# A change to a kernel

A Trainium2 kernel in raw Bass. Each change is traced through the code before it is run; then its result is given, and at the end why.

## The inputs

From the reference program:

~~~python
kernel_name = 'mk_macaron_d1_jaxref_r8_3f3598'
~~~

The reference program's inputs, by name, type and shape:

~~~text
L0_attn_x: float32 [2, 1024, 128]
L0_attn_q_w1: float32 [128, 128]
L0_attn_q_b1: float32 [128]
L0_attn_q_w2: float32 [128, 128]
L0_attn_q_b2: float32 [128]
L0_attn_k_w1: float32 [128, 128]
L0_attn_k_b1: float32 [128]
L0_attn_k_w2: float32 [128, 128]
L0_attn_k_b2: float32 [128]
L0_attn_v_w: float32 [128, 128]
L0_attn_v_b: float32 [128]
L0_attn_g_w: float32 [128, 128]
L0_attn_g_b: float32 [128]
L0_attn_p_w: float32 [128, 128]
L0_attn_p_b: float32 [128]
L0_ffn_cn_w1: float32 [128, 128]
L0_ffn_cn_b1: float32 [128]
L0_ffn_cn_w2: float32 [128, 64]
L0_ffn_cn_b2: float32 [64]
L0_ffn_cn_w3: float32 [64, 32]
L0_ffn_cn_b3: float32 [32]
L0_ffn_cn_w4: float32 [32, 1]
L0_ffn_cn_b4: float32 [1]
L0_ffn_gc_w1: float32 [128, 64]
L0_ffn_gc_b1: float32 [64]
L0_ffn_gc_w2: float32 [64, 32]
L0_ffn_gc_b2: float32 [32]
L0_ffn_gc_w3: float32 [32, 1]
L0_ffn_gc_b3: float32 [1]
L0_ffn_adaptive_range: float32 [1]
~~~

## The kernel

This version passes the check below.

~~~python
import concourse.bass as bass
import concourse.mybir as mybir
from concourse.alu_op_type import AluOpType as ALU
from contextlib import ExitStack
B, N, D, H = 2, 1024, 128, 16
HD = D // H
SLOTS = B * N // D
T = N // SLOTS
GROUPS, GS = 4, SLOTS // 4
GW = GS * D
CYCLES = 3
ITEMS = CYCLES * GROUPS
SCALE = HD ** -0.5
EPS = 1e-5
EXP_TOP = 2.0 ** 60
BASE_COUPLING = 0.1
EARLY = dict(ident=(0, 128), w1=(128, 256), w1t=(256, 384), vec=(384, 400), sel=(400, 402))
NET = dict(w2=(0, 64), w3=(64, 128), w4=(128, 132), gc1=(132, 196), gc2=(196, 228), gc3=(228, 229))
ATT = dict(q1=(0, 128), k1=(128, 256), v=(256, 384), g=(384, 512), q2=(512, 640), k2=(640, 768),
           p=(768, 896), mask=(896, 1024), ones=(1024, 1152))
VEC = dict(b1=0, b2=1, b3=2, q1=3, k1=4, v=5, b4=6, gc1=7, gc2=8, gc3=9, range=10)
ROWS = dict(g=0, q2=1, k2=2, p=3)
def width(table):
    return max(end for _, end in table.values())
def build(nc, x, early, net, att, rows, out):
    f32, bf16 = mybir.dt.float32, mybir.dt.bfloat16
    ACT = mybir.ActivationFunctionType
    scratch = nc.dram_tensor("x_mid_scratch", (B * N, D), f32).ap()
    with ExitStack() as ctx:
        def sb(name, shape, dt=f32):
            return ctx.enter_context(nc.sbuf_tensor(name, shape, dt))
        def sem(name):
            return ctx.enter_context(nc.semaphore(name))
        early_sb = sb("early_sb", [128, width(EARLY)])
        net_sb = sb("net_sb", [128, width(NET)])
        att_sb = sb("att_sb", [128, width(ATT)])
        rows_sb = sb("rows_sb", [3, 4 * D])
        def E(name):
            return early_sb[:, EARLY[name][0]:EARLY[name][1]]
        def W(name, parts=128):
            return net_sb[0:parts, NET[name][0]:NET[name][1]]
        def A(name):
            return att_sb[:, ATT[name][0]:ATT[name][1]]
        def vec(name, parts=128):
            at = EARLY["vec"][0] + VEC[name]
            return early_sb[0:parts, at:at + 1]
        ident = E("ident")
        derived = sb("derived", [128, 4])
        half_b4, half_gb3, range_07, range_03 = (derived[:, i:i + 1] for i in range(4))
        minus_half = sb("minus_half", [128, GS])
        ones_bf = sb("ones_bf", [128, 128], bf16)
        row_rest = sb("row_rest", [3, 4 * D])
        row_hi = sb("row_hi", [3, 4 * D], bf16)
        row_mid = sb("row_mid", [3, 4 * D], bf16)
        row_lo = sb("row_lo", [3, 4 * D], bf16)
        row_pick = sb("row_pick", [3, 4 * D])
        row_part = sb("row_part", [3, 4 * D])
        bias_rows = sb("bias_rows", [128, 4 * D], bf16)
        x_in = sb("x_in", [128, SLOTS, D])
        x_mid = sb("x_mid", [128, SLOTS, D])
        x_att = sb("x_att", [128, SLOTS, D])
        x_out = sb("x_out", [128, SLOTS, D])
        ln = sb("ln", [128, SLOTS, D])
        tln = sb("tln", [128, SLOTS, D])
        lnT = sb("lnT", [128, SLOTS * D])
        pq = sb("pq", [128, SLOTS, 2, D])
        pre = sb("pre", [128, SLOTS, D])
        rot = sb("rot", [128, SLOTS, D])
        token_sum = sb("token_sum", [128, 2, GROUPS, B])
        stats = sb("stats", [128, 3 * GROUPS, GS, 6])
        moments = sb("moments", [128, 3 * GROUPS, GS, 2])
        small = sb("small", [128, 3 * GROUPS, 4, GS])
        h1 = sb("h1", [128, 2, GW])
        h2 = sb("h2", [128, 2, GW // 2])
        h3 = sb("h3", [128, 2, GW // 4])
        tf = sb("tf", [128, 2 * ITEMS, GS])
        coef = sb("coef", [128, 2 * GROUPS, 16, GS])
        gf = sb("gf", [128, 2, 8])
        g2x = sb("g2x", [32, 2, 128])
        alpha = sb("alpha", [128, 2])
        h1q = sb("h1q", [128, B, SLOTS, T])
        h1k = sb("h1k", [128, B, SLOTS, T])
        vT = sb("vT", [128, B, SLOTS, T])
        gate = sb("gate", [128, SLOTS, D])
        qk = sb("qk", [128, 8, GS, D])
        am = sb("am", [128, B, D])
        ai = sb("ai", [128, B, D])
        zr = sb("zr", [128, B, D])
        zi = sb("zi", [128, B, D])
        mix = sb("mix", [128, B, D])
        og = sb("og", [128, H, SLOTS, HD])
        ogT = sb("ogT", [128, H, D])
        bank = [ctx.enter_context(nc.psum_tensor(f"bank{i}", [128, 512], f32)) for i in range(8)]
        trans_ps = bank[0:2]
        pq_ps = bank[2:4]
        l2_ps, l3_ps, l4_ps, gf_ps = bank[4:8]
        x_loaded = [sem(f"x_loaded{g}") for g in range(GROUPS)]
        early_loaded, net_loaded, att_loaded, rows_loaded = (
            sem(n) for n in ("early_loaded", "net_loaded", "att_loaded", "rows_loaded"))
        x_mid_stored, x_att_loaded, out_stored = (sem(n) for n in ("x_mid_stored", "x_att_loaded", "out_stored"))
        consts_ready, signs_ready, bias_rows_ready, pool_step, dve_step = (
            sem(n) for n in ("consts_ready", "signs_ready", "bias_rows_ready", "pool_step", "dve_step"))
        stats_ready, moments_ready, rstd_ready, ln_ready, tln_ready = (
            sem(n) for n in ("stats_ready", "moments_ready", "rstd_ready", "ln_ready", "tln_ready"))
        trans_done, trans_read, pq_done, pq_read = (
            sem(n) for n in ("trans_done", "trans_read", "pq_done", "pq_read"))
        coupling_ready, rot_ready, finish_coef_ready, twisted_ready = (
            sem(n) for n in ("coupling_ready", "rot_ready", "finish_coef_ready", "twisted_ready"))
        pre_ready, l2_done, gelu2_done, l3_done, gelu3_done, l4_done, tanh_done = (
            sem(n) for n in ("pre_ready", "l2_done", "gelu2_done", "l3_done", "gelu3_done", "l4_done", "tanh_done"))
        gf_pe, gf_act, x_mid_ready, x_out_ready = (sem(n) for n in ("gf_pe", "gf_act", "x_mid_ready", "x_out_ready"))
        proj1_done, proj1_read, qk_done, exp_done, clamp_done, log_done, soft_done = (
            sem(n) for n in ("proj1_done", "proj1_read", "qk_done", "exp_done", "clamp_done", "log_done",
                             "soft_done"))
        a_done, am_ready, zsum_done, mix_ready, mixed_done, og_ready, proj_done, x_att_ready = (
            sem(n) for n in ("a_done", "am_ready", "zsum_done", "mix_ready", "mixed_done", "og_ready",
                             "proj_done", "x_att_ready"))
        def use_ln(f, g):
            return 24 * f + (0, 1, 3, 5)[g]
        def use_pre(f, s):
            return 24 * f + ((2, 4, 6, 7)[s] if s < GROUPS else GROUPS + s)
        def use_ln_att(g):
            return 16 + g
        def use_og(hg):
            return 20 + hg
        LN_SRC = [x_in, x_mid, x_att]
        def group(t, g):
            return t[:, GS * g:GS * g + GS]
        block = ctx.enter_context(nc.Block())
        @block.sync
        def _(sp):
            x_v = x.rearrange("(p s) f -> p s f", p=128)
            for g in range(GROUPS):
                sp.dma_start(group(x_in, g), x_v[:, GS * g:GS * g + GS, :]).then_inc(x_loaded[g], 16)
            sp.dma_start(rows_sb[:, :], rows).then_inc(rows_loaded, 16)
            sp.dma_start(att_sb[:, :], att).then_inc(att_loaded, 16)
            s_v = scratch.rearrange("(p s) f -> p s f", p=128)
            for g in range(GROUPS):
                sp.wait_ge(x_mid_ready, g + 1)
                sp.dma_start(s_v[:, GS * g:GS * g + GS, :], group(x_mid, g)).then_inc(x_mid_stored, 16)
            sp.wait_ge(x_mid_stored, 16 * GROUPS)
            for b in range(B):
                sp.dma_start(x_att[T * b:T * b + T, :, :],
                             scratch[N * b:N * b + N, :].rearrange("(h t) f -> t h f", t=T)
                             ).then_inc(x_att_loaded, 16)
            for g in range(GROUPS):
                sp.wait_ge(x_out_ready, g + 1)
                for b in range(B):
                    dst = out[N * b + GS * T * g:N * b + GS * T * (g + 1), :].rearrange("(h t) f -> t h f", t=T)
                    sp.dma_start(dst, x_out[T * b:T * b + T, GS * g:GS * g + GS, :]).then_inc(out_stored, 16)
            sp.wait_ge(out_stored, 16 * GROUPS * B)
        @block.gpsimd
        def _(pool):
            steps = [0]
            def then(ins):
                steps[0] += 1
                ins.then_inc(pool_step, 1)
                pool.wait_ge(pool_step, steps[0])
            def rstd(n, apply):
                mv, o = moments[:, n], small[:, n]
                pool.wait_ge(moments_ready, n + 1)
                nc.gpsimd.tensor_scalar(o[:, 0], mv[:, :, 0], -1.0, 0.0, ALU.mult, ALU.add)
                then(nc.gpsimd.tensor_scalar(o[:, 1], mv[:, :, 1], 1.0, EPS, ALU.mult, ALU.add))
                then(nc.gpsimd.tensor_tensor(o[:, 2], o[:, 1], minus_half[:, :], ALU.pow))
                ins = nc.gpsimd.tensor_tensor(o[:, 3], o[:, 2], o[:, 0], ALU.mult)
                ins.then_inc(rstd_ready, 1)
                if apply:
                    pool.wait_ge(rstd_ready, n + 1)
                    layer, g = divmod(n, GROUPS)
                    for j in range(GS):
                        last = nc.gpsimd.tensor_scalar(ln[:, GS * g + j], LN_SRC[layer][:, GS * g + j],
                                                       o[:, 2, j:j + 1], o[:, 3, j:j + 1], ALU.mult, ALU.add)
                    last.then_inc(ln_ready, 1)
            def rotate(f, g):
                pool.wait_ge(coupling_ready, ITEMS * f + g + 1)
                for j in range(GS):
                    at = GS * g + j
                    last = nc.gpsimd.tensor_scalar(rot[:, at], pq[:, at, 0], coef[:, GROUPS * f + g, 0, j:j + 1],
                                                   -1.0, ALU.mult, ALU.mult)
                then(last)
                nc.gpsimd.tensor_tensor(group(rot, g), group(rot, g), group(pq, g)[:, :, 1],
                                        ALU.add).then_inc(rot_ready, 1)
            def scale_twisted(f, g):
                pool.wait_ge(tln_ready, GROUPS * f + g + 1)
                pool.wait_ge(finish_coef_ready, GROUPS * f + g + 1)
                for j in range(GS):
                    t = tln[:, GS * g + j]
                    last = nc.gpsimd.tensor_scalar(t, t, coef[:, GROUPS * f + g, 12, j:j + 1], 0.0,
                                                   ALU.mult, ALU.add)
                last.then_inc(twisted_ready, 1)
            nc.gpsimd.memset(minus_half[:, :], -0.5)
            nc.gpsimd.memset(ones_bf[:, :], 1.0)
            then(nc.gpsimd.memset(bias_rows[:, :], 0.0))
            rstd(0, apply=False)
            pool.wait_ge(early_loaded, 16)
            pool.wait_ge(rstd_ready, 1)
            for p in (0, 96):
                m = early_sb[p:p + 32, EARLY["w1t"][0]:EARLY["w1t"][1]]
                ins = nc.gpsimd.tensor_scalar(m, m, -1.0, 0.0, ALU.mult, ALU.add)
                ins.then_inc(signs_ready, 1)
            pool.wait_ge(signs_ready, 2)
            nc.gpsimd.tensor_scalar(half_b4, vec("b4"), 0.5, 0.0, ALU.mult, ALU.add)
            nc.gpsimd.tensor_scalar(half_gb3, vec("gc3"), 0.5, 0.0, ALU.mult, ALU.add)
            nc.gpsimd.tensor_scalar(range_07, vec("range"), 0.7, 0.0, ALU.mult, ALU.add)
            nc.gpsimd.tensor_scalar(range_03, vec("range"), 0.3, 0.0, ALU.mult, ALU.add).then_inc(consts_ready, 1)
            for g in range(1, GROUPS):
                rstd(g, apply=False)
            pool.wait_ge(rows_loaded, 16)
            then(nc.gpsimd.tensor_copy(row_hi[:, :], rows_sb[:, :]))
            then(nc.gpsimd.tensor_tensor(row_rest[:, :], rows_sb[:, :], row_hi[:, :], ALU.subtract))
            then(nc.gpsimd.tensor_copy(row_mid[:, :], row_rest[:, :]))
            then(nc.gpsimd.tensor_tensor(row_rest[:, :], row_rest[:, :], row_mid[:, :], ALU.subtract))
            then(nc.gpsimd.tensor_scalar(row_pick[:, :], row_hi[:, :], ident[0:3, 0:1], 0.0, ALU.mult, ALU.add))
            then(nc.gpsimd.tensor_scalar(row_part[:, :], row_mid[:, :], ident[0:3, 1:2], 0.0, ALU.mult, ALU.add))
            then(nc.gpsimd.tensor_tensor(row_pick[:, :], row_pick[:, :], row_part[:, :], ALU.add))
            then(nc.gpsimd.tensor_scalar(row_part[:, :], row_rest[:, :], ident[0:3, 2:3], 0.0, ALU.mult, ALU.add))
            nc.gpsimd.tensor_tensor(bias_rows[0:3, :], row_pick[:, :], row_part[:, :],
                                    ALU.add).then_inc(bias_rows_ready, 1)
            pool.wait_ge(bias_rows_ready, 1)
            for g in range(GROUPS):
                rotate(0, g)
            for g in range(GROUPS):
                scale_twisted(0, g)
                if g >= 1:
                    rstd(GROUPS + g - 1, apply=True)
            rstd(2 * GROUPS - 1, apply=True)
            for g in range(GROUPS):
                rstd(2 * GROUPS + g, apply=True)
            for g in range(GROUPS):
                rotate(1, g)
            for g in range(GROUPS):
                scale_twisted(1, g)
        @block.scalar
        def _(act):
            act.dma_start(early_sb[:, :], early).then_inc(early_loaded, 16)
            act.dma_start(net_sb[:, :], net).then_inc(net_loaded, 16)
            nc.scalar.preload_act_table_set("gelu_and_others")
            def take_transposed(use, dst, func=ACT.Identity, bias=0.0):
                act.wait_ge(trans_done, use + 1)
                nc.scalar.activation(dst, trans_ps[use % 2][:, :], func, bias=bias).then_inc(trans_read, 1)
            def gelu1(f, s):
                n = ITEMS * f + s
                if n >= 2:
                    act.wait_ge(l2_done, n - 1)
                take_transposed(use_pre(f, s), h1[:, n % 2], ACT.Gelu, vec("b1"))
            def gelu2(f, s):
                n = ITEMS * f + s
                act.wait_ge(l2_done, n + 1)
                if n >= 2:
                    act.wait_ge(l3_done, n - 1)
                nc.scalar.activation(h2[:, n % 2], l2_ps[:, 0:GW // 2], ACT.Gelu,
                                     bias=vec("b2")).then_inc(gelu2_done, 1)
            def gelu3(f, s):
                n = ITEMS * f + s
                act.wait_ge(l3_done, n + 1)
                if n >= 2:
                    act.wait_ge(l4_done, n - 1)
                nc.scalar.activation(h3[:, n % 2], l3_ps[:, 0:GW // 4], ACT.Gelu,
                                     bias=vec("b3")).then_inc(gelu3_done, 1)
            def tanh(f, s):
                n = ITEMS * f + s
                act.wait_ge(l4_done, n + 1)
                nc.scalar.activation(tf[:, n], l4_ps[:, 0:GS], ACT.Tanh, bias=half_b4, scale=0.5
                                     ).then_inc(tanh_done, 1)
            def take_ln(f, g):
                act.wait_ge(trans_done, use_ln(f, g) + 1)
                for b in range(B):
                    src = trans_ps[use_ln(f, g) % 2][:, :].rearrange("p (s b t) -> p b s t", s=GS, b=B)[:, b]
                    dst = lnT[:, GW * g:GW * g + GW].rearrange("p (s b t) -> p b s t", s=GS, b=B)[:, b]
                    last = nc.scalar.activation(dst, src, ACT.Identity, accum_out=token_sum[:, f, g, b:b + 1])
                last.then_inc(trans_read, 1)
            def take_pq(f, g):
                for half in range(2):
                    act.wait_ge(pq_done, 2 * (GROUPS * f + g) + half + 1)
                    at = GS * g + 2 * half
                    nc.scalar.activation(pq[:, at:at + 2].rearrange("p s k e -> p (s k e)"), pq_ps[half][:, :],
                                         ACT.Identity).then_inc(pq_read, 1)
            def twist(f, g):
                src = group(ln, g).rearrange("p s (q e) -> p s q e", q=4)
                dst = group(tln, g).rearrange("p s (q e) -> p s q e", q=4)
                nc.scalar.activation(dst[:, :, 0:4:3], src[:, :, 2:0:-1], ACT.Identity)
                nc.scalar.activation(dst[:, :, 1:3], src[:, :, 3::-3], ACT.Identity,
                                     scale=-1.0).then_inc(tln_ready, 1)
            def context_step(f, k):
                act.wait_ge(gf_pe, 3 * f + k + 1)
                if k == 0:
                    ins = nc.scalar.activation(gf[0:64, f, 2:4], gf_ps[0:64, 8:10], ACT.Gelu, bias=vec("gc1", 64),
                                               scale=1.0 / N)
                elif k == 1:
                    wide = gf_ps[0:32, 16:18].unsqueeze(2).to_broadcast([32, B, T])
                    ins = nc.scalar.activation(g2x[:, f, :].rearrange("p (b t) -> p b t", b=B), wide, ACT.Gelu,
                                               bias=vec("gc2", 32))
                else:
                    ins = nc.scalar.activation(gf[:, f, 6:7], gf_ps[:, 24:25], ACT.Tanh, bias=half_gb3, scale=0.5)
                ins.then_inc(gf_act, 1)
            def ffn(f):
                take_ln(f, 0)
                take_ln(f, 1)
                take_pq(f, 0)
                for k in range(ITEMS + 2):
                    if 1 <= k < ITEMS + 1:
                        gelu2(f, k - 1)
                    if k < ITEMS:
                        gelu1(f, k)
                    if k in (2, 3):
                        context_step(f, 2 * (k - 2))
                    if k >= 2:
                        tanh(f, k - 2)
                    if 1 <= k < ITEMS + 1:
                        gelu3(f, k - 1)
                    if k + 2 < GROUPS:
                        take_ln(f, k + 2)
                    if k + 1 < GROUPS:
                        take_pq(f, k + 1)
                    if k == 2:
                        context_step(f, 1)
                    if GROUPS <= k < 2 * GROUPS:
                        twist(f, k - GROUPS)
            act.wait_ge(early_loaded, 16)
            act.wait_ge(consts_ready, 1)
            ffn(0)
            for g in range(GROUPS):
                take_transposed(use_ln_att(g), lnT[:, GW * g:GW * g + GW])
                for i, (dst, bias) in enumerate(((h1q, vec("q1")), (h1k, vec("k1")), (vT, vec("v")), (gate, 0.0))):
                    act.wait_ge(proj1_done, 4 * g + i + 1)
                    if i == 3:
                        d, src = group(dst, g).rearrange("p s e -> p (s e)"), bank[2 + i][:, :]
                    else:
                        d = dst[:, :, GS * g:GS * g + GS, :].rearrange("p b s t -> p s b t")
                        src = bank[2 + i][:, :].rearrange("p (s b t) -> p s b t", s=GS, b=B)
                    nc.scalar.activation(d, src, ACT.Gelu, bias=bias).then_inc(proj1_read, 1)
            nc.scalar.preload_act_table_set("natural_log_exp_and_others")
            for n in range(8 + 2):
                if n < 8:
                    act.wait_ge(qk_done, n + 1)
                    e = qk[:, n].rearrange("p s e -> p (s e)")
                    nc.scalar.activation(e, bank[2 + n % 4][:, :], ACT.Exp).then_inc(exp_done, 1)
                if n >= 2:
                    act.wait_ge(clamp_done, n - 1)
                    e = qk[:, n - 2].rearrange("p s e -> p (s e)")
                    nc.scalar.activation(e, e, ACT.Ln, bias=1.0).then_inc(log_done, 1)
            nc.scalar.preload_act_table_set("gelu_and_others")
            for hg in range(GROUPS):
                take_transposed(use_og(hg), group(ogT, hg).rearrange("p h e -> p (h e)"))
            ffn(1)
        @block.vector
        def _(dve):
            steps = [0]
            def then(ins):
                steps[0] += 1
                ins.then_inc(dve_step, 1)
                dve.wait_ge(dve_step, steps[0])
            def bn_stats(n):
                layer, g = divmod(n, GROUPS)
                if layer == 0:
                    dve.wait_ge(x_loaded[g], 16)
                else:
                    dve.wait_ge((x_mid_ready, x_att_ready)[layer - 1], g + 1)
                for j in range(GS):
                    last = nc.vector.bn_stats(stats[:, n, j], LN_SRC[layer][:, GS * g + j])
                last.then_inc(stats_ready, 1)
                dve.wait_ge(stats_ready, n + 1)
                for j in range(GS):
                    last = nc.vector.bn_aggr(moments[:, n, j], stats[:, n, j])
                last.then_inc(moments_ready, 1)
            def normalise(g):
                dve.wait_ge(rstd_ready, g + 1)
                for j in range(GS):
                    last = nc.vector.tensor_scalar(ln[:, GS * g + j], x_in[:, GS * g + j],
                                                   small[:, g, 2, j:j + 1], small[:, g, 3, j:j + 1],
                                                   ALU.mult, ALU.add)
                last.then_inc(ln_ready, 1)
            def cf(f, g, a, b=None):
                c = coef[:, GROUPS * f + g]
                return c[:, a] if b is None else c[:, a:b]
            def coupling(f, s):
                n = ITEMS * f + s
                dve.wait_ge(tanh_done, n + 1)
                nc.vector.tensor_scalar(cf(f, s % GROUPS, s // GROUPS), tf[:, n], range_03, alpha[:, f:f + 1],
                                        ALU.mult, ALU.add).then_inc(coupling_ready, 1)
                dve.wait_ge(coupling_ready, n + 1)
            def update(f, s):
                cycle, g = divmod(s, GROUPS)
                coupling(f, s - GROUPS)
                if cycle == 2:
                    dve.wait_ge(rot_ready, GROUPS * f + g + 1)
                for j in range(GS):
                    at = GS * g + j
                    if cycle == 1:
                        turn, base = pq[:, at, 1], pq[:, at, 0]
                    else:
                        turn, base = rot[:, at], pre[:, at]
                    last = nc.vector.scalar_tensor_tensor(
                        pre[:, at], turn, cf(f, g, cycle - 1)[:, j:j + 1], base, ALU.mult, ALU.add)
                last.then_inc(pre_ready, 1)
                if cycle == 2:
                    nc.vector.tensor_tensor(cf(f, g, 3), cf(f, g, 0), cf(f, g, 1), ALU.mult)
                    then(nc.vector.tensor_tensor(cf(f, g, 4), cf(f, g, 0), cf(f, g, 1), ALU.add))
                    for row, src, by, plus in ((5, 3, -0.5, 0.5), (8, 3, -0.5, 0.5), (6, 4, 0.5, 0.0),
                                               (7, 4, -0.5, 0.0)):
                        nc.vector.tensor_scalar(cf(f, g, row), cf(f, g, src), by, plus, ALU.mult, ALU.add)
            def finish(f, g):
                src, dst = ((x_in, x_mid), (x_att, x_out))[f]
                coupling(f, 2 * GROUPS + g)
                c3 = cf(f, g, 2).unsqueeze(1).to_broadcast([128, 2, GS])
                then(nc.vector.tensor_tensor(cf(f, g, 9, 11), cf(f, g, 7, 9), c3, ALU.mult))
                nc.vector.tensor_tensor(cf(f, g, 11, 13), cf(f, g, 5, 7), cf(f, g, 9, 11),
                                        ALU.add).then_inc(finish_coef_ready, 1)
                dve.wait_ge(finish_coef_ready, GROUPS * f + g + 1)
                for j in range(GS):
                    at = GS * g + j
                    last = nc.vector.scalar_tensor_tensor(
                        dst[:, at], ln[:, at], cf(f, g, 11)[:, j:j + 1], src[:, at], ALU.mult, ALU.add)
                then(last)
                dve.wait_ge(twisted_ready, GROUPS * f + g + 1)
                nc.vector.tensor_tensor(group(dst, g), group(dst, g), group(tln, g),
                                        ALU.add).then_inc((x_mid_ready, x_out_ready)[f], 1)
            def ffn_cycles(f):
                dve.wait_ge(consts_ready, 1)
                dve.wait_ge(gf_act, 3 * f + 3)
                then(nc.vector.tensor_scalar(alpha[:, f:f + 1], gf[:, f, 6:7], range_07, BASE_COUPLING,
                                             ALU.mult, ALU.add))
                for s in range(GROUPS, ITEMS):
                    update(f, s)
            bn_stats(0)
            bn_stats(1)
            for g in range(GROUPS):
                normalise(g)
                if g + 2 < GROUPS:
                    bn_stats(g + 2)
            ffn_cycles(0)
            for g in range(GROUPS):
                finish(0, g)
                bn_stats(GROUPS + g)
            def mix_first(b):
                dve.wait_ge(a_done, b + 1)
                nc.vector.tensor_tensor(am[:, b], bank[6 + b][:, 0:D], A("mask"), ALU.mult).then_inc(am_ready, 1)
            def mix_second(b):
                dve.wait_ge(zsum_done, b + 1)
                nc.vector.tensor_scalar(zr[:, b], bank[6 + b][:, D:2 * D], float(D), None, ALU.add)
                dve.wait_ge(am_ready, b + 1)
                then(nc.vector.tensor_tensor(ai[:, b], am[:, b], ident, ALU.add))
                then(nc.vector.reciprocal(zi[:, b], zr[:, b]))
                nc.vector.tensor_tensor(mix[:, b], ai[:, b], zi[:, b], ALU.mult).then_inc(mix_ready, 1)
            dve.wait_ge(att_loaded, 16)
            for n in range(8 + 3):
                if n >= 3:
                    dve.wait_ge(log_done, n - 2)
                    e = qk[:, n - 3].rearrange("p s e -> p (s e)")
                    nc.vector.tensor_tensor(e, e, bank[2 + (n - 3) % 4][:, :], ALU.max).then_inc(soft_done, 1)
                if n < 8:
                    dve.wait_ge(exp_done, n + 1)
                    e = qk[:, n].rearrange("p s e -> p (s e)")
                    nc.vector.tensor_scalar(e, e, EXP_TOP, None, ALU.min).then_inc(clamp_done, 1)
                if n == 8:
                    mix_first(0)
                if n == 9:
                    mix_second(0)
            mix_first(1)
            mix_second(1)
            for g in range(GROUPS):
                dve.wait_ge(mixed_done, g + 1)
                nc.vector.tensor_tensor(og[:, :, GS * g:GS * g + GS, :].rearrange("p h j n -> p j h n"),
                                        bank[2 + g][:, :].rearrange("p (j h n) -> p j h n", j=GS, h=H),
                                        group(gate, g).rearrange("p j (h n) -> p j h n", h=H),
                                        ALU.mult).then_inc(og_ready, 1)
            dve.wait_ge(x_att_loaded, 16 * B)
            for hg in range(GROUPS):
                dve.wait_ge(proj_done, hg + 1)
                r = group(x_att, hg).rearrange("p h e -> p (h e)")
                nc.vector.tensor_tensor(r, bank[2 + hg][:, :], r, ALU.add).then_inc(x_att_ready, 1)
                bn_stats(2 * GROUPS + hg)
            ffn_cycles(1)
            for g in range(GROUPS):
                finish(1, g)
        @block.tensor
        def _(pe):
            def transpose_group(use, tiles):
                if use >= 2:
                    pe.wait_ge(trans_read, use - 1)
                for j, tile in enumerate(tiles):
                    last = nc.tensor.transpose(trans_ps[use % 2][:, D * j:D * j + D], tile, ident)
                last.then_inc(trans_done, 1)
            def transpose_ln(layer, g, use):
                pe.wait_ge(ln_ready, GROUPS * layer + g + 1)
                transpose_group(use, [ln[:, GS * g + j] for j in range(GS)])
            def products_pq(f, g):
                pe.wait_ge(trans_read, use_ln(f, g) + 1)
                for half in range(2):
                    if f or g:
                        pe.wait_ge(pq_read, 2 * (GROUPS * f + g) + half - 1)
                    for j in range(2):
                        at = D * (GS * g + 2 * half + j)
                        last = nc.tensor.matmul(pq_ps[half][:, 2 * D * j:2 * D * (j + 1)], lnT[:, at:at + D],
                                                early_sb[:, EARLY["w1"][0]:EARLY["w1t"][1]],
                                                start=True, stop=True)
                    last.then_inc(pq_done, 1)
            def transpose_pre(f, s):
                cycle, g = divmod(s, GROUPS)
                if cycle == 0:
                    pe.wait_ge(pq_read, 2 * (GROUPS * f + g) + 2)
                    tiles = [pq[:, GS * g + j, 0] for j in range(GS)]
                else:
                    pe.wait_ge(pre_ready, 2 * GROUPS * f + s - GROUPS + 1)
                    tiles = [pre[:, GS * g + j] for j in range(GS)]
                transpose_group(use_pre(f, s), tiles)
            def layer2(f, s):
                n = ITEMS * f + s
                pe.wait_ge(trans_read, use_pre(f, s) + 1)
                if n:
                    pe.wait_ge(gelu2_done, n)
                if n == ITEMS:
                    pe.wait_ge(x_att_ready, 3)
                for half in range(2):
                    last = nc.tensor.matmul(l2_ps[64 * half:64 * half + 64, 0:GW // 2], W("w2"),
                                            h1[:, n % 2, GW // 2 * half:GW // 2 * (half + 1)],
                                            start=True, stop=True)
                last.then_inc(l2_done, 1)
            def layer3(f, s):
                n = ITEMS * f + s
                pe.wait_ge(gelu2_done, n + 1)
                if n:
                    pe.wait_ge(gelu3_done, n)
                if n == ITEMS:
                    pe.wait_ge(x_att_ready, 4)
                for half in range(2):
                    last = nc.tensor.matmul(l3_ps[64 * half:64 * half + 64, 0:D], W("w3"),
                                            h2[:, n % 2, D * half:D * half + D], start=True, stop=True)
                last.then_inc(l3_done, 1)
            def layer4(f, s):
                n = ITEMS * f + s
                pe.wait_ge(gelu3_done, n + 1)
                if n:
                    pe.wait_ge(tanh_done, n)
                nc.tensor.matmul(l4_ps[:, 0:GS], h3[:, n % 2], W("w4"), start=True, stop=True).then_inc(l4_done, 1)
            def context_step(f, k):
                if k == 0:
                    pe.wait_ge(trans_read, use_ln(f, GROUPS - 1) + 1)
                    for g in range(GROUPS):
                        ins = nc.tensor.matmul(gf_ps[0:64, 8:10], W("gc1"), token_sum[:, f, g],
                                               start=(g == 0), stop=(g == GROUPS - 1))
                else:
                    pe.wait_ge(gf_act, 3 * f + k)
                    if k == 1:
                        ins = nc.tensor.matmul(gf_ps[0:32, 16:18], W("gc2", 64), gf[0:64, f, 2:4],
                                               start=True, stop=True)
                    else:
                        ins = nc.tensor.matmul(gf_ps[:, 24:25], g2x[:, f], W("gc3", 32), start=True, stop=True)
                ins.then_inc(gf_pe, 1)
            def ffn(f):
                transpose_ln(2 * f, 0, use_ln(f, 0))
                transpose_ln(2 * f, 1, use_ln(f, 1))
                products_pq(f, 0)
                for k in range(ITEMS + 2):
                    if k < ITEMS:
                        transpose_pre(f, k)
                    if k in (2, 3):
                        context_step(f, 2 * (k - 2))
                    if k >= 2:
                        layer4(f, k - 2)
                    if 1 <= k < ITEMS + 1:
                        layer3(f, k - 1)
                    if k + 2 < GROUPS:
                        transpose_ln(2 * f, k + 2, use_ln(f, k + 2))
                    if k + 1 < GROUPS:
                        products_pq(f, k + 1)
                    if k == 2:
                        context_step(f, 1)
                    if k < ITEMS:
                        layer2(f, k)
            def biased(dst, row, tiles, weights):
                bias = bias_rows[:, D * ROWS[row]:D * ROWS[row] + D].unsqueeze(1).to_broadcast([128, GS, D])
                nc.tensor.matmul(dst[:, :].rearrange("p (j e) -> p j e", j=GS), ones_bf[:, :], bias,
                                 start=True, stop=False, skip_group_check=True)
                for j, tile in enumerate(tiles):
                    last = nc.tensor.matmul(dst[:, D * j:D * j + D], tile, weights, start=False,
                                            stop=(j == GS - 1), skip_group_check=True)
                return last
            pe.wait_ge(early_loaded, 16)
            pe.wait_ge(net_loaded, 16)
            pe.wait_ge(signs_ready, 2)
            ffn(0)
            pe.wait_ge(gelu2_done, ITEMS)
            pe.wait_ge(gelu3_done, ITEMS)
            pe.wait_ge(att_loaded, 16)
            pe.wait_ge(bias_rows_ready, 1)
            for g in range(GROUPS):
                transpose_ln(1, g, use_ln_att(g))
                pe.wait_ge(trans_read, use_ln_att(g) + 1)
                for i, name in enumerate(("q1", "k1", "v")):
                    if g:
                        pe.wait_ge(proj1_read, 4 * (g - 1) + i + 1)
                    nc.tensor.matmul(bank[2 + i][:, :], A(name), lnT[:, GW * g:GW * g + GW],
                                     start=True, stop=True).then_inc(proj1_done, 1)
                if g:
                    pe.wait_ge(proj1_read, 4 * g)
                biased(bank[5], "g", [lnT[:, D * (GS * g + j):D * (GS * g + j + 1)] for j in range(GS)],
                       A("g")).then_inc(proj1_done, 1)
            def softplus_inputs(i):
                b, u = divmod(i, 2)
                for x_, (h, row) in enumerate(((h1q, "q2"), (h1k, "k2"))):
                    n = 2 * i + x_
                    if i < 2:
                        pe.wait_ge(proj1_read, 4 * (GROUPS - 1) + n + 1)
                    else:
                        pe.wait_ge(soft_done, n - 3)
                    tiles = [h[:, b, 8 * u + 2 * j:8 * u + 2 * j + 2, :].rearrange("p s t -> p (s t)")
                             for j in range(GS)]
                    biased(bank[2 + n % 4], row, tiles, A(row)).then_inc(qk_done, 1)
            def product_qk(i):
                b, u = divmod(i, 2)
                pe.wait_ge(soft_done, 2 * i + 2)
                if i == 0:
                    pe.wait_ge(tanh_done, ITEMS)
                for j in range(GS):
                    last = nc.tensor.matmul(bank[6 + b][:, 0:D], qk[:, 2 * i + 1, j], qk[:, 2 * i, j],
                                            start=(u == 0 and j == 0), stop=(u == 1 and j == GS - 1))
                if u == 1:
                    last.then_inc(a_done, 1)
            def z_sum(b):
                pe.wait_ge(am_ready, b + 1)
                nc.tensor.matmul(bank[6 + b][:, D:2 * D], A("ones"), am[:, b], start=True,
                                 stop=True).then_inc(zsum_done, 1)
            softplus_inputs(0)
            softplus_inputs(1)
            product_qk(0)
            softplus_inputs(2)
            product_qk(1)
            softplus_inputs(3)
            z_sum(0)
            product_qk(2)
            product_qk(3)
            z_sum(1)
            for g in range(GROUPS):
                pe.wait_ge(soft_done, 4 + g + 1)
                pe.wait_ge(mix_ready, B)
                for j in range(GS):
                    for b in range(B):
                        last = nc.tensor.matmul(bank[2 + g][T * b:T * b + T, D * j:D * j + D],
                                                vT[:, b, GS * g + j, :], mix[:, b], start=True, stop=True)
                last.then_inc(mixed_done, 1)
            pe.wait_ge(og_ready, GROUPS)
            def transpose_og(hg):
                transpose_group(use_og(hg), [og[:, GS * hg + j].rearrange("p j n -> p (j n)") for j in range(GS)])
            transpose_og(0)
            for hg in range(GROUPS):
                if hg + 1 < GROUPS:
                    transpose_og(hg + 1)
                pe.wait_ge(trans_read, use_og(hg) + 1)
                biased(bank[2 + hg], "p", [ogT[:, GS * hg + j] for j in range(GS)], A("p")).then_inc(proj_done, 1)
            pe.wait_ge(x_att_ready, 2)
            ffn(1)
def kernel(**inputs):
    import numpy as np
    import concourse.bacc as bacc
    from concourse import mybir as mb
    from concourse.bass_utils import run_bass_kernel_spmd
    a = {k.replace("L0_", "", 1): np.asarray(v) for k, v in inputs.items()}
    early = np.zeros((128, width(EARLY)), np.float32)
    net = np.zeros((128, width(NET)), np.float32)
    att = np.zeros((128, width(ATT)), np.float32)
    def put(dst, table, name, value, row=0, col=0):
        c = table[name][0] + col
        dst[row:row + value.shape[0], c:c + value.shape[1]] = value
    put(early, EARLY, "ident", np.eye(128, dtype=np.float32))
    w1 = a["ffn_cn_w1"]
    put(early, EARLY, "w1", w1)
    put(early, EARLY, "w1t", np.concatenate([w1[64:96], w1[96:128], w1[0:32], w1[32:64]]))
    for b in range(B):
        early[T * b:T * b + T, EARLY["sel"][0] + b] = 1.0 / N
    columns = dict(b1=(a["ffn_cn_b1"], 1), b2=(a["ffn_cn_b2"], 2), b3=(a["ffn_cn_b3"], 4),
                   q1=(a["attn_q_b1"], 1), k1=(a["attn_k_b1"], 1), v=(a["attn_v_b"], 1), b4=(a["ffn_cn_b4"], 128),
                   gc1=(a["ffn_gc_b1"], 1), gc2=(a["ffn_gc_b2"], 1), gc3=(a["ffn_gc_b3"], 128),
                   range=(a["ffn_adaptive_range"], 128))
    for name, (value, times) in columns.items():
        v = np.tile(value, times)
        early[0:v.shape[0], EARLY["vec"][0] + VEC[name]] = v
    put(net, NET, "w2", a["ffn_cn_w2"])
    for i in range(2):
        put(net, NET, "w3", a["ffn_cn_w3"], 64 * i, 32 * i)
    for i, slot in enumerate((0, 2, 1, 3)):
        put(net, NET, "w4", a["ffn_cn_w4"], 32 * i, slot)
    for i in (1, 2, 3):
        put(net, NET, f"gc{i}", a[f"ffn_gc_w{i}"])
    for name, key in dict(q1="q_w1", k1="k_w1", v="v_w", g="g_w", q2="q_w2", k2="k_w2", p="p_w").items():
        put(att, ATT, name, a["attn_" + key].T)
    put(att, ATT, "mask", np.kron(np.eye(H), np.full((HD, HD), SCALE)).astype(np.float32))
    put(att, ATT, "ones", np.ones((128, 128), np.float32))
    rows = np.tile(np.concatenate([a["attn_g_b"], a["attn_q_b2"], a["attn_k_b2"], a["attn_p_b"]])[None], (3, 1))
    arrays = dict(x=np.ascontiguousarray(a["attn_x"].reshape(B * N, D)), early=early, net=net, att=att,
                  rows=np.ascontiguousarray(rows))
    nc = bacc.Bacc("TRN2", target_bir_lowering=False, num_devices=1)
    args = [nc.dram_tensor(f"in_{k}", v.shape, mb.dt.from_np(v.dtype), kind="ExternalInput").ap()
            for k, v in arrays.items()]
    out = nc.dram_tensor("out_x", (B * N, D), mb.dt.float32, kind="ExternalOutput").ap()
    build(nc, *args, out)
    r = run_bass_kernel_spmd(nc, [{f"in_{k}": v for k, v in arrays.items()}], core_ids=[0])
    return r.results[0]["out_x"].reshape(B, N, D)
~~~

## The check

Each version is built for the chip and then run in the instruction-level simulator with its race detector on. The run must end, and the outputs must be finite and agree with the reference within bounds. A version can fail by a data race, a semaphore race, a deadlock, NaN or inf, wrong values, a read of memory that it has not written, or a refusal by the build. The simulator fills memory that was never written with NaN and refuses most reads of bytes that still belong to an earlier tile. The race detector takes semaphore waits and drains, with what follows from them, as order. Queue order serves between TensorE's matmuls and transposes, except in the row-tile case below; on another engine it does not order a compute instruction's write after an earlier compute instruction's read, whatever the distance. It also counts as data races, when nothing orders them, two engines on one PSUM bank and 32-partition quadrant, reads included; two matmuls from different row tiles of one tiling mode into one bank and quadrant; and two Pool instructions in which different Q7 cores both read or both write the same 16 partitions, the cores being counted from each operand's start partition. A wait on an engine's compute instruction covers its earlier compute instructions. Most reads of SBUF or PSUM bytes last written under another tensor's name are refused, padding included.

## Change 1, to the kernel above

~~~diff
--- before.py
+++ after.py
@@ -98,8 +98,8 @@
         early_loaded, net_loaded, att_loaded, rows_loaded = (
             sem(n) for n in ("early_loaded", "net_loaded", "att_loaded", "rows_loaded"))
         x_mid_stored, x_att_loaded, out_stored = (sem(n) for n in ("x_mid_stored", "x_att_loaded", "out_stored"))
-        consts_ready, signs_ready, bias_rows_ready, pool_step, dve_step = (
-            sem(n) for n in ("consts_ready", "signs_ready", "bias_rows_ready", "pool_step", "dve_step"))
+        ones_ready, consts_ready, signs_ready, bias_rows_ready, pool_step, dve_step = (
+            sem(n) for n in ("ones_ready", "consts_ready", "signs_ready", "bias_rows_ready", "pool_step", "dve_step"))
         stats_ready, moments_ready, rstd_ready, ln_ready, tln_ready = (
             sem(n) for n in ("stats_ready", "moments_ready", "rstd_ready", "ln_ready", "tln_ready"))
         trans_done, trans_read, pq_done, pq_read = (
@@ -189,23 +189,13 @@
                                                    ALU.mult, ALU.add)
                 last.then_inc(twisted_ready, 1)
             nc.gpsimd.memset(minus_half[:, :], -0.5)
-            nc.gpsimd.memset(ones_bf[:, :], 1.0)
+            nc.gpsimd.memset(ones_bf[:, :], 1.0).then_inc(ones_ready, 1)
             then(nc.gpsimd.memset(bias_rows[:, :], 0.0))
             rstd(0, apply=False)
-            pool.wait_ge(early_loaded, 16)
-            pool.wait_ge(rstd_ready, 1)
-            for p in (0, 96):
-                m = early_sb[p:p + 32, EARLY["w1t"][0]:EARLY["w1t"][1]]
-                ins = nc.gpsimd.tensor_scalar(m, m, -1.0, 0.0, ALU.mult, ALU.add)
-                ins.then_inc(signs_ready, 1)
-            pool.wait_ge(signs_ready, 2)
-            nc.gpsimd.tensor_scalar(half_b4, vec("b4"), 0.5, 0.0, ALU.mult, ALU.add)
-            nc.gpsimd.tensor_scalar(half_gb3, vec("gc3"), 0.5, 0.0, ALU.mult, ALU.add)
-            nc.gpsimd.tensor_scalar(range_07, vec("range"), 0.7, 0.0, ALU.mult, ALU.add)
-            nc.gpsimd.tensor_scalar(range_03, vec("range"), 0.3, 0.0, ALU.mult, ALU.add).then_inc(consts_ready, 1)
             for g in range(1, GROUPS):
                 rstd(g, apply=False)
             pool.wait_ge(rows_loaded, 16)
+            pool.wait_ge(early_loaded, 16)
             then(nc.gpsimd.tensor_copy(row_hi[:, :], rows_sb[:, :]))
             then(nc.gpsimd.tensor_tensor(row_rest[:, :], rows_sb[:, :], row_hi[:, :], ALU.subtract))
             then(nc.gpsimd.tensor_copy(row_mid[:, :], row_rest[:, :]))
@@ -317,6 +307,14 @@
                     if GROUPS <= k < 2 * GROUPS:
                         twist(f, k - GROUPS)
             act.wait_ge(early_loaded, 16)
+            for dst, src, by in ((half_b4, "b4", 0.5), (half_gb3, "gc3", 0.5), (range_07, "range", 0.7),
+                                 (range_03, "range", 0.3)):
+                ins = nc.scalar.activation(dst, vec(src), ACT.Identity, scale=by)
+            ins.then_inc(consts_ready, 1)
+            for p in (0, 96):
+                m = early_sb[p:p + 32, EARLY["w1t"][0]:EARLY["w1t"][1]]
+                ins = nc.scalar.activation(m, m, ACT.Identity, scale=-1.0)
+            ins.then_inc(signs_ready, 1)
             act.wait_ge(consts_ready, 1)
             ffn(0)
             for g in range(GROUPS):
@@ -475,6 +473,9 @@
                 finish(1, g)
         @block.tensor
         def _(pe):
+            def keep_warm(free_bank, times):
+                for _ in range(times):
+                    nc.tensor.matmul(free_bank[:, 0:128], ones_bf[:, :], ones_bf[:, :], start=True, stop=True)
             def transpose_group(use, tiles):
                 if use >= 2:
                     pe.wait_ge(trans_read, use - 1)
@@ -576,9 +577,11 @@
                     last = nc.tensor.matmul(dst[:, D * j:D * j + D], tile, weights, start=False,
                                             stop=(j == GS - 1), skip_group_check=True)
                 return last
+            pe.wait_ge(ones_ready, 1)
+            keep_warm(gf_ps, 50)
             pe.wait_ge(early_loaded, 16)
             pe.wait_ge(net_loaded, 16)
-            pe.wait_ge(signs_ready, 2)
+            pe.wait_ge(signs_ready, 1)
             ffn(0)
             pe.wait_ge(gelu2_done, ITEMS)
             pe.wait_ge(gelu3_done, ITEMS)
~~~

### Trace

1. The hunks in order.
 - Semaphores: `ones_ready` is added and the other names stay.
 - Pool: the `ones_bf` memset gains `.then_inc(ones_ready, 1)`. The block that waits for `early_loaded` and `rstd_ready`, negates two parts of `w1t`, waits `signs_ready` 2 and fills `derived` is removed. An `early_loaded` wait is placed after the `rows_loaded` wait.
 - ScalarE: four activations fill `derived` and increment `consts_ready`. Two in-place activations negate `early_sb[0:32]` and `early_sb[96:128]` in columns 256:384 and increment `signs_ready` once.
 - TensorE: `keep_warm` is added and called as `keep_warm(gf_ps, 50)` after a wait on `ones_ready`. The `signs_ready` wait falls from 2 to 1.

2. Semaphore count. The lists give 4 + 4 + 3 + 6 (with the new one) + 5 + 4 + 4 + 7 + 4 + 7 + 8 = 56. The Trainium skill gives 256 per core, so the addition fits.

3. `ones_ready`. It has one increment, on the memset that writes `ones_bf`, and one wait, `pe.wait_ge(ones_ready, 1)`. The matmuls read 128 x 128 bf16, all of it written by that memset under that name. The later reads in `biased` are covered by the same wait on the same queue. No later instruction writes `ones_bf`.

4. Do the 50 warm matmuls disturb bank 7? Each writes `gf_ps[:, 0:128]`, 512 bytes of the 2 KiB bank, with K = 128 and M = 128 in one row tile.
 - Between the fifty there is TensorE queue order only, which the check accepts.
 - The next writer is `context_step(0, 0)`, into columns 8:10 of partitions 0:64, K = 128, on TensorE too.
 - ScalarE first reads bank 7 after `act.wait_ge(gf_pe, 1)`. That increment is on the last gc1 matmul, behind all fifty. No engine shares the bank earlier.

5. Could the set `has_written` bits spoil a later sum? The warm matmuls set bits in columns 0:128 of four quadrants. The gc1 group opens with `start=(g == 0)`, which per the Trainium skill clears the bank's bits over the quadrants written, here 0 and 1. Trips g = 1, 2, 3 then accumulate onto the fresh value. The gc2 write at 16:18 and the gc3 write at 24:25 each use `start=True` and so overwrite. In the attention, `bank[7]` is opened by `start=(u == 0 and j == 0)`. The warm value 128.0 in untouched columns is never read: the readers take 8:10, 16:18, 24:25, later 0:128 and 128:256 after fresh writes.

6. `signs_ready`. It now has one increment, on the second negation (p = 96), and TensorE waits for 1. The first negation (p = 0) has no increment of its own. The Trainium skill calls ScalarE's queue strict FIFO, and the check says a wait on an engine's compute instruction covers its earlier compute instructions, so both halves are ordered before `products_pq`. Each row is negated exactly once: rows 0:32 and 96:128, as in the removed loop. The other readers of `early_sb` at that time take other columns: `ident` 0:128, `vec` 384:400.

7. Are the ScalarE writes ordered after the load? `act.wait_ge(early_loaded, 16)` stands immediately before the new block. The single DMA on that semaphore brings 16, so 16 means all data landed. The in-place activation reads and writes the same fp32 elements in one instruction, on 32 partitions starting at 0 or 96, a quadrant boundary. Source and destination are both SBUF. Identity with a scale of -1.0 is already used in `twist` under the same loaded set, and the product is exact.

8. `derived`. Columns 0 to 3 receive 0.5*b4, 0.5*gc3, 0.7*range and 0.3*range, with default bias zero, the same values as before. Each source is a `vec` column that the host zero-fills and the DMA loads on 128 partitions. The increment is on the fourth activation. ScalarE itself waits `consts_ready` 1 before `ffn(0)`, which covers `half_b4` and `half_gb3` as bias reads. VectorE waits `consts_ready` 1 in `ffn_cycles`, before `range_07` and, later in its queue, `range_03`. One increment in total means no wait has two candidates.

9. What went with Pool's removed waits? The `rstd_ready` 1 wait separated `rstd(0)` from a Pool instruction at partition 96, where the cores are counted from another start. That instruction is gone.
 - The question is whether `rstd(1)` may follow `rstd(0)` directly. It writes `small[:, 1]` and reads `moments[:, 1]`; the last instruction of `rstd(0)` touches `small[:, 0]`. All start at partition 0, so each core keeps its own 16 partitions.
 - The increments of `rstd_ready` come in order: `rstd(1)` waits through `then` on later Pool instructions, twice, before its own increment. The wait covers the earlier one, so a wait for 1 is met by `rstd(0)` only.

10. Pool's remaining reads of `early_sb`. `ident[0:3, 0:1]`, `[.., 1:2]` and `[.., 2:3]` are used in the `row_pick` and `row_part` steps. All lie after the moved `early_loaded` wait. `rstd(1)` to `rstd(3)` read only `moments`, `minus_half` and `small`. `minus_half` was covered by the `then` on the `bias_rows` memset behind it.

11. Did another engine lean on Pool's progress through the old increments? TensorE reads `bias_rows` after `bias_rows_ready` 1, which is still there. VectorE reads `small` after `rstd_ready`. ScalarE read nothing of Pool's through `consts_ready`. Nothing is left uncovered.

12. Deadlock. ScalarE needs only its own load. Pool needs `moments_ready` from VectorE, which needs `x_loaded`; then the row load and the early load, both issued without waits. TensorE needs the memset, the loads and ScalarE's negations, none of which waits on TensorE. `ffn(0)` begins with its earlier waits, so no cycle forms.

13. Weighing. The riskiest new access is the first in-place negation without its own increment. It is closed by the single `signs_ready` increment on the later ScalarE instruction, together with `pe.wait_ge(signs_ready, 1)`. The warm matmuls in bank 7 are closed by the `start=True` writes and the `gf_pe` wait. A small doubt remains over how the builder treats an activation on partitions 96:128 with its default bias. The forecast is a pass.

Verdict before the run: it passes the check (chance of passing: 92 in 100).

### Result

The version passed the check.

## Why change 1 passed

A near version failed with a data race:

~~~text
RaceCondition: Single-core race (core 0)
READ(early_sb) without proper synchronization with prior op WRITE(early_sb) that updates early_loaded to 16, but this READ only waited on early_loaded >= 0. The prior op is SDMA packets on HWDGE queue of Activation (qActDynamicHW) engines 0,1,2,3,4,5,6,7,8,9,10,11,12,13,14,15 (#0 on engine 0).
Prior Instruction I-337 : ACT DMACopy out=[dt.float32@early_sb_set:[[402, 128], [1, 402]]] in=[dt.float32@in_early_set:[[402, 128], [1, 402]]] queue=qActDynamicHW mode=Copy oob_is_err=True cce_op=AluOpType.bypass single_packet=False ant_dge_precooked=True  update:S[early_loaded]+=16
[cut]
~~~

From that version to this one:

~~~diff
--- before.py
+++ after.py
@@ -196,4 +196,5 @@
                 rstd(g, apply=False)
             pool.wait_ge(rows_loaded, 16)
+            pool.wait_ge(early_loaded, 16)
             then(nc.gpsimd.tensor_copy(row_hi[:, :], rows_sb[:, :]))
             then(nc.gpsimd.tensor_tensor(row_rest[:, :], rows_sb[:, :], row_hi[:, :], ALU.subtract))
~~~

The change removes Pool's early block, and with it `pool.wait_ge(early_loaded, 16)`. Pool still reads `early_sb` afterwards: the three steps that form `row_pick` and `row_part` take `ident[0:3, 0:1]`, `ident[0:3, 1:2]` and `ident[0:3, 2:3]` as pointer scalars. ScalarE's own `act.wait_ge(early_loaded, 16)` orders nothing on Pool's queue, and `rows_loaded` belongs to another DMA, issued from `sp`. The line that keeps the version right is the `pool.wait_ge(early_loaded, 16)` re-added after the `rows_loaded` wait.

The near version lacks exactly that line. Its message names a READ of `early_sb` that "only waited on early_loaded >= 0" against the DMA that fills `early_sb`. The reading instruction is cut from the message; it is likely the first `ident` read, in the `row_pick` step. In the kernel before the change, the wait in the removed block covered these reads.

The rule comes from the message and the check: a read must be ordered after the DMA that fills its bytes, and a wait that leads back to the DMA's full increment gives that order. The Trainium skill's DMA page agrees that only the full 16 means all data landed. The moved negations hold through ScalarE's wait and the one `signs_ready` increment on the later instruction.

The trace in hindsight. The forecast was right. Step 10 decided it: it lists the three `ident` reads and places them after the moved wait, the very line whose absence made the near version fail. Step 9 holds: the two `then` instructions of `rstd(1)` come after `rstd(0)`'s `rstd_ready` increment and before `rstd(1)`'s own. Step 11 is partly false: before the change ScalarE did read Pool's `half_b4` and `half_gb3` through `consts_ready`. ScalarE now writes both itself and waits `consts_ready` 1 before `ffn(0)`, so the step's conclusion stands. Step 2's 56 recounts: 4+4+3+6+5+4+4+7+4+7+8 = 56. Step 13's doubt about activations on partitions 96:128 is settled by the pass, for the build and simulator. Chip timing of the warm matmuls: not run.

To carry over. When a block that holds a DMA wait moves to another engine, list every later read of that buffer on the engine it left, pointer scalars included, and find a wait there that covers the load.
